# A change to a kernel

A Trainium2 kernel in Tile for eight cores. Each change is traced through the code before it is run; then its result is given, and at the end why.

## The inputs

From the reference program:

~~~python
kernel_name = 'mk_seq_preln_d1_jaxref_r4_1d669d'
~~~

The reference program's inputs, by name, type and shape, before any split over the cores:

~~~text
L0_attn_x: bfloat16 [8, 1024, 256]
L0_attn_ln_g: bfloat16 [256]
L0_attn_ln_b: bfloat16 [256]
L0_attn_W_in: bfloat16 [256, 1024]
L0_attn_conv_w: bfloat16 [512, 1, 4]
L0_attn_conv_b: bfloat16 [512]
L0_attn_W_xproj: bfloat16 [512, 96]
L0_attn_W_dt: bfloat16 [64, 512]
L0_attn_b_dt: bfloat16 [512]
L0_attn_A_log: bfloat16 [512, 16]
L0_attn_D_param: bfloat16 [512]
L0_attn_W_out: bfloat16 [512, 256]
L0_ffn_Wg: bfloat16 [256, 8]
L0_ffn_bg: bfloat16 [8]
L0_ffn_W1: bfloat16 [8, 256, 512]
L0_ffn_b1: bfloat16 [8, 512]
L0_ffn_W2: bfloat16 [8, 512, 256]
L0_ffn_b2: bfloat16 [8, 256]
L0_ffn_gamma: bfloat16 [256]
L0_ffn_beta: bfloat16 [256]
~~~

## The kernel

This version passes the check below.

~~~python
import contextlib
from concourse import mybir
from concourse.masks import make_identity
F = mybir.ActivationFunctionType
A = mybir.AluOpType
BF = mybir.dt.bfloat16
F32 = mybir.dt.float32
ET = mybir.EngineType
TCS = [256, 256, 256, 128, 128]
NCH = len(TCS)
OFF = [sum(TCS[:i]) for i in range(NCH)]
NTS = [t // 128 for t in TCS]
SPU = [512 // t for t in TCS]
UPK = [16 // k for k in SPU]
NUS = [4 * k for k in UPK]
QUICK = [False, False, True, True, True]
GU = [sum(NUS[:i]) for i in range(NCH + 1)]
NST = 16
SEQ = 1024
EPS = 1e-5
def input_shard_spec():
    return {"L0_attn_x": (("core_a", "core_b", "hbm"), None, None)}
def kernel(tc, ins, outs):
    nc = tc.nc
    V, S, P, T = nc.vector, nc.scalar, nc.gpsimd, nc.tensor
    out = outs[0]
    p = {k.replace("L0_", ""): v for k, v in ins.items()}
    x = p["attn_x"]
    events = []
    def at(t, f, *a):
        events.append((t, len(events), f, a))
    with contextlib.ExitStack() as es:
        cst = es.enter_context(tc.sbuf_pool(name="cst", bufs=1))
        sb = es.enter_context(tc.sbuf_pool(name="sb", bufs=2))
        ps = es.enter_context(tc.psum_pool(name="ps", bufs=1))
        def mm():
            return ps.tile([128, 512], F32, name="mm", tag="mm", bufs=3)
        xt = cst.tile([128, 8, 256], BF, name="xt")
        xv = x[0, :, :].rearrange("(b q) d -> q b d", q=128)
        Win = cst.tile([128, 2, 1024], BF, name="Win")
        winv = p["attn_W_in"][:, :].rearrange("(k q) n -> q k n", q=128)
        rows = cst.tile([16, 128], BF, name="rows")
        cwr = sb.tile([1, 2048], BF, name="cwr", tag="dg", bufs=4)
        nk = cst.tile([128, 512], BF, name="nk")
        V.memset(nk[:], -1.0 / 256)
        nc.sync.dma_start(out=xt[:, 0:2, :], in_=xv[:, 0:2, :])
        nc.scalar.dma_start(out=Win[:, :, 0:512], in_=winv[:, :, 0:512])
        nc.sync.dma_start(out=cwr[:], in_=p["attn_conv_w"][:, :, :].rearrange("a b c -> b (a c)"))
        r0 = 0
        rowidx = {}
        for nm, ap, eng in (("g", p["attn_ln_g"], nc.sync), ("b", p["attn_ln_b"], nc.sync), ("cb", p["attn_conv_b"], nc.scalar), ("bdt", p["attn_b_dt"], nc.sync), ("D", p["attn_D_param"], nc.sync)):
            k = ap.shape[0] // 128
            eng.dma_start(out=rows[r0:r0 + k, :], in_=ap[:].rearrange("(k q) -> k q", q=128))
            rowidx[nm] = r0
            r0 += k
        nc.scalar.dma_start(out=Win[:, :, 512:], in_=winv[:, :, 512:])
        Alog = cst.tile([128, 4, NST], BF, name="Alog")
        nc.gpsimd.dma_start(out=Alog[:], in_=p["attn_A_log"][:, :].rearrange("(k q) n -> q k n", q=128))
        Wxp = cst.tile([128, 4, 96], BF, name="Wxp")
        nc.sync.dma_start(out=Wxp[:], in_=p["attn_W_xproj"][:, :].rearrange("(k q) n -> q k n", q=128))
        Wdt = cst.tile([64, 512], BF, name="Wdt")
        nc.sync.dma_start(out=Wdt[:], in_=p["attn_W_dt"][:, :])
        nc.sync.dma_start(out=xt[:, 2:8, :], in_=xv[:, 2:8, :])
        I = cst.tile([128, 128], BF, name="I")
        I2 = cst.tile([128, 128, 2], BF, name="I2")
        ones = cst.tile([1, 128], BF, name="ones")
        mhalf = cst.tile([128, 16], F32, name="mhalf")
        zz = cst.tile([128, 8], F32, name="zz")
        sel = cst.tile([8, 8, 128], BF, name="sel")
        sel1 = cst.tile([8, 8, 128], BF, name="sel1")
        vec = cst.tile([128, 16], F32, name="vec")
        cws = sb.tile([128, 4, 512], BF, name="cws", tag="Cb", bufs=4)
        dD = cst.tile([128, 4, 128], BF, name="dD")
        Wc = [cst.tile([128, 2, 512], BF, name=f"Wc{k}") for k in range(4)]
        u = cst.tile([128, 4, SEQ], BF, name="u")
        z = cst.tile([128, 4, SEQ], BF, name="z")
        dl = cst.tile([128, 4, SEQ], BF, name="dl")
        hT = cst.tile([128, 2, 4 + SEQ], BF, name="hT")
        xr = cst.tile([128, 8, 256], BF, name="xr")
        h = cst.tile([128, 8, 256], BF, name="h")
        Bt = cst.tile([128, 8, 16], BF, name="Bt")
        Aneg = cst.tile([128, 4, NST], F32, name="Aneg")
        bs = cst.tile([128, 8, 6], F32, name="bs")
        mv = cst.tile([128, 8, 2], F32, name="mv")
        q = cst.tile([128, 2, 8], F32, name="q")
        qk = cst.tile([128, 4, 8], F32, name="qk")
        cdram = nc.dram_tensor("cdram", [NST, SEQ], BF)
        st = [dict() for _ in range(NCH)]
        W = {}
        def col(nm, i):
            return vec[:, rowidx[nm] + i:rowidx[nm] + i + 1]
        def consts0():
            V.memset(mhalf[:], -0.5)
            V.memset(zz[:], 0.0)
            V.memset(ones[:], 1.0)
            V.memset(hT[:, :, 0:4], 0.0)
            make_identity(nc, I[:])
        at(-5.0, consts0)
        def warm(n):
            pt = ps.tile([128, 512], F32, name="acc", tag="acc", bufs=1)
            for i in range(n):
                T.matmul(pt[:], lhsT=nk[:, 0:128], rhs=nk[:], start=True, stop=True)
        def vecs():
            pr = mm()
            T.matmul(pr[:, 0:16], lhsT=rows[:, :], rhs=I[:16, :16], start=True, stop=True)
            V.tensor_copy(vec[:], pr[:, 0:16])
        def cwp(k):
            pt = mm()
            T.matmul(pt[:], lhsT=ones[:], rhs=cwr[:].rearrange("o (c k) -> o k c", k=4)[:, k, :], start=True, stop=True)
            S.activation(cws[:, k, :], pt[:], F.Copy)
        def wcmul(i):
            k, kt = i // 2, i % 2
            (P if i in (3, 5) else V).tensor_tensor(Wc[k][:, kt, :], Win[:, kt, 0:512], cws[:, k, :], A.mult)
        def late_loads(after):
            def ld(name, shape, src):
                t = cst.tile(shape, BF, name=name)
                i = nc.sync.dma_start(out=t[:], in_=src)
                tc.add_manual_dep(i.ins, after.ins.name, mybir.DependencyInfo(mybir.DependencyClass.Sync, mybir.DependencyReason.DATA), reason="late load")
                W[name] = t
            ld("b1", [8, 512], p["ffn_b1"][:, :])
            ld("Wout", [128, 4, 256], p["attn_W_out"][:, :].rearrange("(k q) n -> q k n", q=128))
            ld("Wg", [128, 2, 8], p["ffn_Wg"][:, :].rearrange("(k q) n -> q k n", q=128))
            ld("b2", [8, 256], p["ffn_b2"][:, :])
            ld("gam", [128, 256], p["ffn_gamma"][:].rearrange("(a d) -> a d", a=1).broadcast_to([128, 256]))
            ld("bet", [128, 256], p["ffn_beta"][:].rearrange("(a d) -> a d", a=1).broadcast_to([128, 256]))
            ld("bg", [1, 8], p["ffn_bg"][:].rearrange("(a d) -> a d", a=1))
            ld("W1", [128, 8, 2, 512], p["ffn_W1"][:, :, :].rearrange("e (k q) f -> q e k f", q=128))
            ld("W2", [128, 8, 4, 256], p["ffn_W2"][:, :, :].rearrange("e (k q) f -> q e k f", q=128))
        def lateconst():
            V.tensor_copy(I2[:], I[:].rearrange("q (t o) -> q t o", o=1).broadcast_to([128, 128, 2]))
            P.tensor_scalar(sel[:], I[0:8, 0:8].rearrange("q (e o) -> q e o", o=1).broadcast_to([8, 8, 128]), 1.0 / 256, None, A.mult)
            P.tensor_copy(sel1[:], I[0:8, 0:8].rearrange("q (e o) -> q e o", o=1).broadcast_to([8, 8, 128]))
            for k in range(4):
                P.tensor_scalar(dD[:, k, :], I[:], col("D", k), None, A.mult)
        def w1fold(e):
            pt = mm()
            T.matmul(pt[:], lhsT=nk[:, 0:128], rhs=W["W1"][:, e, 0, :], start=True, stop=False)
            T.matmul(pt[:], lhsT=nk[:, 0:128], rhs=W["W1"][:, e, 1, :], start=False, stop=False)
            T.matmul(pt[:], lhsT=sel[:, e, :], rhs=W["b1"][:, :], start=False, stop=True)
            vb = sb.tile([128, 512], BF, name="vb", bufs=2)
            S.activation(vb[:], pt[:], F.Copy)
            return vb
        def w1fold2(e, cell):
            nc.gpsimd.dma_start(out=W["W1"][:, e, :, :], in_=cell[e][:].rearrange("q (o f) -> q o f", o=1).broadcast_to([128, 2, 512]), accum_op=A.add)
        def pstat(lo, hi):
            for b in range(lo, hi):
                V.bn_stats(bs[:, b, :], xt[:, b, :])
            for b in range(lo, hi):
                V.bn_aggr(mv[:, b, :], bs[:, b, :])
            V.tensor_scalar(q[:, 0, lo:hi], mv[:, lo:hi, 1], 1.0 + EPS, EPS * EPS, A.mult, A.add)
            P.tensor_tensor(q[:, 0, lo:hi], q[:, 0, lo:hi], mhalf[:, :hi - lo], A.pow)
        def pq1(lo, hi):
            V.tensor_scalar(q[:, 1, lo:hi], mv[:, lo:hi, 1], EPS, None, A.add)
            P.tensor_tensor(q[:, 1, lo:hi], q[:, 1, lo:hi], mhalf[:, :hi - lo], A.pow)
        def ph(lo, hi):
            V.scalar_tensor_tensor(qk[:, 0, lo:hi], mv[:, lo:hi, 0], -1.0, q[:, 0, lo:hi], A.mult, A.mult)
            for b in range(lo, hi):
                i = V.tensor_scalar(h[:, b, :], xt[:, b, :], q[:, 0, b:b + 1], qk[:, 0, b:b + 1], A.mult, A.add)
            return i
        def pxr(lo, hi):
            V.tensor_scalar(qk[:, 1, lo:hi], q[:, 1, lo:hi], 1.0, None, A.add)
            V.scalar_tensor_tensor(qk[:, 2, lo:hi], mv[:, lo:hi, 0], -1.0, q[:, 1, lo:hi], A.mult, A.mult)
            for b in range(lo, hi):
                V.tensor_scalar(xr[:, b, :], xt[:, b, :], qk[:, 1, b:b + 1], qk[:, 2, b:b + 1], A.mult, A.add)
        def phT(c, cell):
            pt = mm()
            for k in range(2):
                for b in range(2):
                    T.matmul(pt[:, k * 256 + b * 128:k * 256 + (b + 1) * 128], lhsT=h[:, 2 * c + b, k * 128:(k + 1) * 128], rhs=I[:], start=True, stop=True)
            cell["hT", c] = pt
        def phT2(c, cell):
            for k in range(2):
                V.tensor_scalar(hT[:, k, 4 + c * 256:260 + c * 256], cell["hT", c][:, k * 256:(k + 1) * 256], col("g", k), col("b", k), A.mult, A.add)
        def pu(c, kp, cell):
            pt = mm()
            t0 = c * 256
            for kk in range(2):
                k = 2 * kp + kk
                i = 0
                for tap in range(4):
                    for kt in range(2):
                        T.matmul(pt[:, kk * 256:(kk + 1) * 256], lhsT=Wc[tap][:, kt, k * 128:(k + 1) * 128], rhs=hT[:, kt, 1 + tap + t0:257 + tap + t0], start=i == 0, stop=i == 7)
                        i += 1
            cell["u", c, kp] = pt
        def pu2(c, kp, cell, func):
            for kk in range(2):
                k = 2 * kp + kk
                S.activation(u[:, k, c * 256:(c + 1) * 256], cell["u", c, kp][:, kk * 256:(kk + 1) * 256], func, bias=col("cb", k))
        def pz(c, kp, cell):
            pt = mm()
            for kk in range(2):
                k = 2 * kp + kk
                for kt in range(2):
                    T.matmul(pt[:, kk * 256:(kk + 1) * 256], lhsT=Win[:, kt, 512 + k * 128:512 + (k + 1) * 128], rhs=hT[:, kt, 4 + c * 256:260 + c * 256], start=kt == 0, stop=kt == 1)
            cell["z", c, kp] = pt
        def pz2(c, kp, cell, func):
            S.activation(z[:, 2 * kp:2 * kp + 2, c * 256:(c + 1) * 256], cell["z", c, kp][:].rearrange("q (k t) -> q k t", k=2), func)
        def pdbc(c, cell):
            ts = slice(c * 256, (c + 1) * 256)
            pt = mm()
            for k in range(4):
                T.matmul(pt[:96, :256], lhsT=Wxp[:, k, :], rhs=u[:, k, ts], start=k == 0, stop=k == 3)
            pb = mm()
            for b in range(2):
                for k in range(4):
                    T.matmul(pb[:, b * 16:(b + 1) * 16], lhsT=u[:, k, c * 256 + b * 128:c * 256 + (b + 1) * 128], rhs=Wxp[:, k, 64:80], start=k == 0, stop=k == 3)
            cell["dbc", c], cell["pB", c] = pt, pb
        def pdbc2(c, cell):
            ts = slice(c * 256, (c + 1) * 256)
            dbc = sb.tile([96, 256], BF, name="dbc")
            V.tensor_copy(dbc[:], cell["dbc", c][:96, :256])
            V.tensor_copy(Bt[:, 2 * c:2 * c + 2, :], cell["pB", c][:, :32].rearrange("q (b n) -> q b n", n=16))
            cell["dbcs", c] = dbc
            nc.sync.dma_start(out=cdram[:, ts], in_=dbc[80:96, :])
        def pdt(c, kp, cell):
            pt = mm()
            for kk in range(2):
                k = 2 * kp + kk
                T.matmul(pt[:, kk * 256:(kk + 1) * 256], lhsT=Wdt[:, k * 128:(k + 1) * 128], rhs=cell["dbcs", c][0:64, :], start=True, stop=True)
            cell["dt", c, kp] = pt
        def pdt2(c, kp, cell, func):
            for kk in range(2):
                k = 2 * kp + kk
                S.activation(dl[:, k, c * 256:(c + 1) * 256], cell["dt", c, kp][:, kk * 256:(kk + 1) * 256], func, bias=col("bdt", k))
        def aneg():
            S.activation(Aneg[:], Alog[:], F.Exp)
        def aneg2():
            V.tensor_scalar(Aneg[:], Aneg[:], -1.0, None, A.mult)
        def q0(c):
            d = st[c]
            o, n = OFF[c], TCS[c]
            d["du"] = sb.tile([128, 4, 256], BF, name="du", bufs=1)
            d["duT"] = sb.tile([128, 2, 512], BF, name="duT")
            V.tensor_tensor(d["du"][:, :, :n], dl[:, :, o:o + n], u[:, :, o:o + n], A.mult)
        def qT(c, b):
            d = st[c]
            pt = mm()
            for k in range(4):
                T.matmul(pt[:, k * 128:(k + 1) * 128], lhsT=d["du"][:, k, b * 128:(b + 1) * 128], rhs=I[:], start=True, stop=True)
            d["pT", b] = pt
        def qT2(c, b):
            if c == 0 and b == 0:
                V.tensor_copy(st[c]["duT"][:, b, :], st[c]["pT", b][:])
            else:
                S.activation(st[c]["duT"][:, b, :], st[c]["pT", b][:], F.Copy)
        def qg(c, b, lo=0, hi=8):
            if lo == 0:
                st[c].setdefault("dg", {})[b] = sb.tile([128, 8, 128, 2], BF, name="dg", tag="dg", bufs=4)
            V.tensor_tensor(
                st[c]["dg"][b][:, lo:hi], I2[:].rearrange("q t (o l) -> q o t l", o=1).broadcast_to([128, hi - lo, 128, 2]),
                Bt[:, OFF[c] // 128 + b, 2 * lo:2 * hi].rearrange("q (h o l) -> q h o l", o=1, l=2).broadcast_to([128, hi - lo, 128, 2]), A.mult)
        def qa0(c):
            a0 = sb.tile([128, 4, NST], F32, name="a0")
            V.tensor_tensor(a0[:], Aneg[:], dl[:, :, OFF[c]:OFF[c] + 1].broadcast_to([128, 4, NST]), A.mult)
            S.activation(a0[:], a0[:], F.Exp)
            st[c]["a0"] = a0
        def qC(c):
            n = TCS[c]
            w = 2048 // n
            st[c]["Cb"] = []
            for j in range(16 // w):
                t = sb.tile([128, 2048], BF, name="Cb", tag="Cb", bufs=4)
                nc.sync.dma_start(out=t[:].rearrange("q (n t) -> q n t", t=n), in_=cdram[w * j:w * j + w, OFF[c]:OFF[c] + n].rearrange("(a n) t -> a n t", a=1).broadcast_to([128, w, n]))
                st[c]["Cb"].append(t)
        NR = 12
        def un(c, i):
            return i // UPK[c], SPU[c] * (i % UPK[c])
        def sbegin(c):
            d = st[c]
            d["carry"] = sb.tile([128, 4, NST], BF, name="carry")
            d["yz"] = sb.tile([128, 4, 256], BF, name="yz")
            if c == 0:
                pairs = [cst.tile([128, 1024], BF, name=f"rg{i}") for i in range(NR // 2)]
                W["ring"] = [pairs[i // 2][:, i % 2 * 512:i % 2 * 512 + 512] for i in range(NR)]
                for t in pairs:
                    V.memset(t[:].rearrange("q (n t) -> q n t", n=4)[:, :, 0:1], 0.0)
                fl = [xt[:].rearrange("q b d -> q (b d)")[:, i * 1024:(i + 1) * 1024] for i in range(2)]
                fl += [w[:].rearrange("q k c -> q (k c)") for w in Wc] + [Win[:, i, :] for i in range(2)] + [hT[:, i, 0:1024] for i in range(2)]
                W["a34"] = fl + [t[:] for t in pairs]
        def sexp(c, i):
            k, n0 = un(c, i)
            n = TCS[c]
            if c == 3:
                a = W["a34"][i]
                for j in range(4):
                    S.activation(a.rearrange("q (h s t) -> q h s t", h=2, t=128)[:, :, j, 1:], dl[:, k, OFF[c]:OFF[c] + 256].rearrange("q (h t) -> q h t", t=128)[:, :, 1:], F.Exp, scale=Aneg[:, k, n0 + j:n0 + j + 1])
                S.activation(a.rearrange("q (s t) -> q s t", t=128)[:, :, 0:1], zz[:].rearrange("q (n o) -> q n o", o=1), F.Copy)
                return
            a = W["ring"][(GU[c] + i) % NR].rearrange("q (n t) -> q n t", t=n)
            for j in range(SPU[c]):
                S.activation(a[:, j, 1:], dl[:, k, OFF[c] + 1:OFF[c] + n], F.Exp, scale=Aneg[:, k, n0 + j:n0 + j + 1])
        def scorr(c, k):
            st[c]["corr", k] = sb.tile([128, NST], BF, name="corr")
            P.tensor_tensor(st[c]["corr", k][:], st[c]["a0"][:, k, :], st[c - 1]["carry"][:, k, :], A.mult)
        def sm(c, i):
            d = st[c]
            k, n0 = un(c, i)
            m = ps.tile([128, 512], F32, name="m", tag="m", bufs=3)
            ops = []
            for j in range(SPU[c]):
                for b in range(NTS[c]):
                    n = n0 + j
                    ops.append((j * TCS[c] + b * 128, 128, d["duT"][:, b, k * 128:(k + 1) * 128], d["dg"][b][:, n // 2, :, n % 2]))
                if c > 0:
                    ops.append((j * TCS[c], 1, I[:], d["corr", k][:, n0 + j:n0 + j + 1]))
            for jj, (o, wd, lt, rh) in enumerate(ops):
                T.matmul(m[:, o:o + wd], lhsT=lt, rhs=rh, start=jj == 0, stop=jj == len(ops) - 1, skip_group_check=True)
            d["m", i] = m
        def sscan(c, i):
            d = st[c]
            if i % 4 == 0:
                d["s", i // 4] = sb.tile([128, 4, 512], BF, name="s", bufs=3)
            if c < 3:
                V.tensor_tensor_scan(d["s", i // 4][:, i % 4, :], W["ring"][(GU[c] + i) % NR], d["m", i][:], 0.0, A.mult, A.add)
            else:
                V.tensor_tensor_scan(d["s", i // 4][:, i % 4, :], W["a34"][i][:, (c - 3) * 512:(c - 2) * 512], d["m", i][:], 0.0, A.mult, A.add)
        def sr(c, i):
            d = st[c]
            k, n0 = un(c, i)
            n = TCS[c]
            r = sb.tile([128, 512], BF, name="r", bufs=6)
            eng = V if (i % 8 == 5 and c == 0) or (c == NCH - 1 and i in (11, 13, 15)) else P
            o = n0 * n % 2048
            eng.tensor_tensor(r[:], d["s", i // 4][:, i % 4, :], d["Cb"][n0 * n // 2048][:, o:o + 512], A.mult)
            d["r", i] = r
            if i % 4 == 3 and c + 1 < NCH:
                lo = SPU[c] * (i // 4 * 4 % UPK[c])
                P.tensor_copy(d["carry"][:, k, lo:lo + 4 * SPU[c]], d["s", i // 4][:].rearrange("q a (n t) -> q (a n) t", t=n)[:, :, n - 1])
        def sy(c, i):
            d = st[c]
            k, n0 = un(c, i)
            n, g = TCS[c], SPU[c]
            if i % 16 == 0:
                d["y"] = ps.tile([128, 512], F32, name="y", tag="y", bufs=1)
                for e in range(g):
                    T.matmul(d["y"][:, e * n:(e + 1) * n], lhsT=dD[:, k + e, :], rhs=u[:, k + e, OFF[c]:OFF[c] + n], start=e == 0, stop=False, skip_group_check=True)
            for j in range(g):
                T.matmul(d["y"][:, (k % g) * n:(k % g + 1) * n], lhsT=I[:], rhs=d["r", i][:, j * n:(j + 1) * n], start=False, stop=i % 16 == 15 and j == g - 1, skip_group_check=True)
        def syz(c, kp):
            d = st[c]
            n, g = TCS[c], SPU[c]
            V.tensor_tensor(d["yz"][:, g * kp:g * kp + g, :n], d["y"][:].rearrange("q (k t) -> q k t", k=g), z[:, g * kp:g * kp + g, OFF[c]:OFF[c] + n], A.mult)
        def ln_stats(c, src):
            d = st[c]
            NT, n = NTS[c], TCS[c]
            b_ = sb.tile([128, 2, 6], F32, name="bst2")
            m_ = sb.tile([128, 2, 2], F32, name="mv2")
            d["lq"] = sb.tile([128, 2, 2], F32, name="lq")
            d["lm"] = m_
            for b in range(NT):
                V.bn_stats(b_[:, b, :], src(b))
            for b in range(NT):
                V.bn_aggr(m_[:, b, :], b_[:, b, :])
            V.tensor_scalar(d["lq"][:, 0, :NT], m_[:, :NT, 1], EPS, None, A.add)
            P.tensor_tensor(d["lq"][:, 0, :NT], d["lq"][:, 0, :NT], mhalf[:, :NT], A.pow)
        def ln_nb(c):
            d = st[c]
            NT, n = NTS[c], TCS[c]
            V.scalar_tensor_tensor(d["lq"][:, 1, :NT], d["lm"][:, :NT, 0], -1.0, d["lq"][:, 0, :NT], A.mult, A.mult)
        def m1(c):
            d = st[c]
            NT, n = NTS[c], TCS[c]
            pt = mm()
            for b in range(NT):
                o = pt[:, b * 256:(b + 1) * 256]
                for k in range(4):
                    T.matmul(o, lhsT=d["yz"][:, k, b * 128:(b + 1) * 128], rhs=W["Wout"][:, k, :], start=k == 0, stop=False)
                T.matmul(o, lhsT=I[:], rhs=xr[:, OFF[c] // 128 + b, :], start=False, stop=True)
            d["p1"] = pt
        def m1b(c):
            d = st[c]
            NT, n = NTS[c], TCS[c]
            d["x2"] = sb.tile([128, 2, 256], F32, name="x2", bufs=1)
            S.activation(d["x2"][:].rearrange("q b d -> q (b d)")[:, :NT * 256], d["p1"][:, :NT * 256], F.Copy)
        def m2(c):
            d = st[c]
            NT, n = NTS[c], TCS[c]
            ln_nb(c)
            d["xf"] = sb.tile([128, 2, 256], BF, name="xf")
            d["x2b"] = sb.tile([128, 2, 256], BF, name="x2b")
            for b in range(NT):
                if c < NCH - 1:
                    S.activation(d["xf"][:, b, :], d["x2"][:, b, :], F.Identity, scale=d["lq"][:, 0, b:b + 1], bias=d["lq"][:, 1, b:b + 1])
                else:
                    V.tensor_scalar(d["xf"][:, b, :], d["x2"][:, b, :], d["lq"][:, 0, b:b + 1], d["lq"][:, 1, b:b + 1], A.mult, A.add)
            P.tensor_tensor(d["x2b"][:, :NT], d["x2"][:, :NT], W["bet"][:].rearrange("q (o d) -> q o d", o=1).broadcast_to([128, NT, 256]), A.add)
        def m3(c):
            d = st[c]
            NT, n = NTS[c], TCS[c]
            pt = mm()
            for k in range(2):
                for b in range(NT):
                    T.matmul(pt[:, k * n + b * 128:k * n + (b + 1) * 128], lhsT=d["xf"][:, b, k * 128:(k + 1) * 128], rhs=I[:], start=True, stop=True)
            d["p3"] = pt
        def m3b(c):
            d = st[c]
            NT, n = NTS[c], TCS[c]
            d["xfT"] = sb.tile([128, 2, 256], BF, name="xfT")[:, :, :n]
            d["xfp"] = sb.tile([128, 2, 256], BF, name="xfp")[:, :, :n]
            if c < NCH - 1:
                S.activation(d["xfT"], d["p3"][:, :2 * n].rearrange("q (k t) -> q k t", k=2), F.Copy)
            else:
                V.tensor_copy(d["xfT"], d["p3"][:, :2 * n].rearrange("q (k t) -> q k t", k=2))
            S.activation(d["xfp"], d["p3"][:, :2 * n].rearrange("q (k t) -> q k t", k=2), F.Copy, bias=1.0)
        def m4(c):
            d = st[c]
            NT, n = NTS[c], TCS[c]
            pt = mm()
            for b in range(NT):
                for k in range(2):
                    T.matmul(pt[:, b * 8:b * 8 + 8], lhsT=d["xfT"][:, k, b * 128:(b + 1) * 128], rhs=W["Wg"][:, k, :], start=k == 0, stop=False)
                T.matmul(pt[:, b * 8:b * 8 + 8], lhsT=ones[:], rhs=W["bg"][:], start=False, stop=True)
            d["p4"] = pt
        def m4b(c):
            d = st[c]
            NT, n = NTS[c], TCS[c]
            nt = NT
            lg = sb.tile([128, 2, 8], F32, name="lg")[:, :nt]
            top = sb.tile([128, 2, 8], F32, name="top")[:, :nt]
            d["lg"], d["top"] = lg, top
            d["ex"] = sb.tile([128, 2, 8], F32, name="ex")[:, :nt]
            V.tensor_copy(lg, d["p4"][:, :nt * 8].rearrange("q (b e) -> q b e", e=8))
            for b in range(nt):
                V.max(top[:, b, :], lg[:, b, :])
            V.tensor_tensor(d["ex"], lg, top[:, :, 0:1].broadcast_to([128, nt, 8]), A.subtract)
            S.activation(d["ex"], d["ex"], F.Exp)
        def m4c(c):
            d = st[c]
            NT, n = NTS[c], TCS[c]
            nt = NT
            w = sb.tile([128, 2, 8], F32, name="w")[:, :nt]
            sm_ = sb.tile([128, 2, 1], F32, name="sm")[:, :nt]
            d["wb"] = sb.tile([128, 2, 8], BF, name="wb")[:, :nt]
            V.tensor_tensor(w, d["lg"], d["top"][:, :, 1:2].broadcast_to([128, nt, 8]), A.is_ge)
            V.tensor_tensor(w, w, d["ex"], A.mult)
            V.reduce_sum(sm_, w, axis=mybir.AxisListType.X)
            V.reciprocal(sm_, sm_[:])
            V.tensor_tensor(d["wb"], w, sm_.broadcast_to([128, nt, 8]), A.mult)
        def m5(c):
            d = st[c]
            NT, n = NTS[c], TCS[c]
            pw = mm()
            for b in range(NT):
                T.matmul(pw[:8, b * 128:(b + 1) * 128], lhsT=d["wb"][:, b, :], rhs=I[:], start=True, stop=True)
            d["pw"] = pw
        def m5b(c):
            d = st[c]
            NT, n = NTS[c], TCS[c]
            d["wT"] = sb.tile([8, 256], BF, name="wT")[:, :n]
            V.tensor_copy(d["wT"], d["pw"][:8, :n])
            if not QUICK[c]:
                dr = nc.dram_tensor(f"wdram{c}", [8, n], BF)
                nc.sync.dma_start(out=dr[:, :], in_=d["wT"])
                d["wB"] = sb.tile([128, 8, 256], BF, name="wB", bufs=1)[:, :, :n]
                nc.sync.dma_start(out=d["wB"], in_=dr[:, :].rearrange("(o e) t -> o e t", o=1).broadcast_to([128, 8, n]))
        def m6(c):
            d = st[c]
            NT, n = NTS[c], TCS[c]
            d["acc"] = ps.tile([128, 512], F32, name="acc", tag="acc", bufs=1)
            for b in range(NT):
                o = d["acc"][:, b * 256:(b + 1) * 256]
                T.matmul(o, lhsT=d["wT"][:, b * 128:(b + 1) * 128], rhs=W["b2"][:], start=b == 0, stop=False, skip_group_check=True)
                T.matmul(o, lhsT=I[:], rhs=d["xf"][:, b, :], start=False, stop=False, skip_group_check=True)
        def wsel(c, e):
            n, g = TCS[c], SPU[c]
            pt = mm()
            for j in range(g):
                T.matmul(pt[:, j * n:(j + 1) * n], lhsT=sel1[:, e + j, :], rhs=st[c]["wT"], start=True, stop=True)
                st[c]["ws", e + j] = pt[:, j * n:(j + 1) * n]
        def mxe(c, e):
            d = st[c]
            n = TCS[c]
            xe = sb.tile([128, 2, 256], BF, name="xe", bufs=3)
            src = d["ws", e] if QUICK[c] else d["wB"][:, e, :]
            V.tensor_tensor(xe[:, :, :n], d["xfp"], src.rearrange("q (a t) -> q a t", a=1).broadcast_to([128, 2, n]), A.mult)
            d["xe", e] = xe
        def mw1(c, e, fp):
            d = st[c]
            n, g = TCS[c], SPU[c]
            pt = mm() if c < NCH - 1 or e % 2 else ps.tile([128, 512], F32, name="m", tag="m", bufs=3)
            for ff in range(g):
                fi = g * fp + ff
                for kt in range(2):
                    T.matmul(pt[:, ff * n:(ff + 1) * n], lhsT=W["W1"][:, e, kt, fi * 128:(fi + 1) * 128], rhs=d["xe", e][:, kt, :n], start=kt == 0, stop=kt == 1)
            d["ph", e, fp] = pt
        def mrelu(c, e, fp):
            d = st[c]
            hh = sb.tile([128, 512], BF, name="hh", bufs=4)
            if (c == NCH - 1 and e % 2):
                V.tensor_scalar(hh[:], d["ph", e, fp][:], 0.0, None, A.max)
            else:
                S.activation(hh[:], d["ph", e, fp][:], F.Relu)
            d["hh", e, fp] = hh
        def mw2(c, e, fp):
            d = st[c]
            n, g = TCS[c], SPU[c]
            last = e == 7 and fp == 4 // g - 1
            for b in range(NTS[c]):
                for ff in range(g):
                    T.matmul(d["acc"][:, b * 256:(b + 1) * 256], lhsT=d["hh", e, fp][:, ff * n + b * 128:ff * n + (b + 1) * 128], rhs=W["W2"][:, e, g * fp + ff, :], start=False, stop=last and b == NTS[c] - 1 and ff == g - 1, skip_group_check=True)
        def m9(c):
            d = st[c]
            NT, n = NTS[c], TCS[c]
            ln_nb(c)
            o = sb.tile([128, 2, 256], BF, name="o")
            d["o"] = o
            for b in range(NT):
                if c < NCH - 1:
                    S.activation(o[:, b, :], d["acc"][:, b * 256:(b + 1) * 256], F.Identity, scale=d["lq"][:, 0, b:b + 1], bias=d["lq"][:, 1, b:b + 1])
                else:
                    V.tensor_scalar(o[:, b, :], d["acc"][:, b * 256:(b + 1) * 256], d["lq"][:, 0, b:b + 1], d["lq"][:, 1, b:b + 1], A.mult, A.add)
        def m10(c):
            d = st[c]
            NT, n = NTS[c], TCS[c]
            o = d["o"]
            E = P if c < NCH - 1 else V
            E.tensor_tensor(o[:, :NT], o[:, :NT], W["gam"][:].rearrange("q (o d) -> q o d", o=1).broadcast_to([128, NT, 256]), A.mult)
            E.tensor_tensor(o[:, :NT], o[:, :NT], d["x2b"][:, :NT], A.add)
        def gather(c):
            d = st[c]
            NT, n = NTS[c], TCS[c]
            ev = sb.tile([128, 4096], BF, name="ev", bufs=1)[:, :8 * NT * 256].rearrange("q (r f) -> q r f", r=8)
            with tc.collective(replica_groups=[list(range(8))], shared_outs=[ev], sems=1) as cc:
                (recv,) = cc.sems
                cc.remote_dma_broadcast_einops(ev, d["o"][:].rearrange("q b d -> q (b d)")[:, :NT * 256], remote_sem=recv, repeat="R p f -> S p R f")
                cc.wait_inc(recv, 16, acquire=[ev])
            for b in range(NT):
                for hf in range(2 if c == NCH - 1 else 1):
                    w = 8 if c < NCH - 1 else 4
                    (nc.scalar if hf else nc.sync).dma_start(
                        out=out[hf * w:hf * w + w, OFF[c] + b * 128:OFF[c] + (b + 1) * 128, :].rearrange("r q d -> q r d"), in_=ev[:, hf * w:hf * w + w, b * 256:(b + 1) * 256])
        cell = {}
        at(-4.9, warm, 8)
        for k in range(4):
            at(-4.8 + .01 * k, cwp, k)
        at(-4.7, aneg)
        at(-4.6, pstat, 0, 2)
        def phf():
            late_loads(ph(0, 2))
        at(-4.5, phf)
        at(-4.4, vecs)
        at(-4.3, phT, 0, cell)
        at(-4.25, warm, 7)
        at(-3.84, aneg2)
        for i in range(8):
            at(-4.2 + 0.01 * i + (.2 if i > 3 else 0), wcmul, i)
        at(-4.1, phT2, 0, cell)
        at(-3.85, lateconst)
        for kp in range(2):
            at(-3.8 + .2 * kp, pu, 0, kp, cell)
            at(-3.7 + .2 * kp, pu2, 0, kp, cell, F.Silu)
        at(-3.2, pdbc, 0, cell)
        at(-3.15, pdbc2, 0, cell)
        for kp in range(2):
            at(-3.1 + .1 * kp, pdt, 0, kp, cell)
            at(-3.05 + .1 * kp, pdt2, 0, kp, cell, F.Softplus)
        at(-2.9, qC, 0)
        at(-2.8, qg, 0, 0, 0, 8)
        at(-2.8, qg, 0, 1, 0, 3)
        at(-2.7, q0, 0)
        at(0.05, qg, 0, 1, 3, 8)
        for b in range(2):
            at(-2.2 + .02 * b, qT, 0, b)
            at(-2.15 + .02 * b, qT2, 0, b)
        at(-2.1, sbegin, 0)
        U = 1.5
        TT = [U * GU[c] for c in range(NCH + 1)]
        L = U * 32
        for c in range(NCH):
            T0 = TT[c]
            if c > 0:
                at(T0 - 16 * U, sbegin, c)
                for k in range(4):
                    at(T0 + U * (UPK[c] * k - 3.2), scorr, c, k)
            for i in range(NUS[c]):
                t = T0 + U * i
                if c < 4:
                    at(max(t - U * (NR - 1.6), -2.0) if c < 3 else T0 + U * (1.3 * i - 12), sexp, c, i)
                at(max(t - U * 2, -1.9), sm, c, i)
                at(t, sscan, c, i)
                at(t + 0.3, sr, c, i)
                at(t + U * 2.5 + (1.7 if i == 16 else 0.2 if i == 17 else 0), sy, c, i)
                if i % 16 == 15:
                    at(t + U * 2.5 + (2.4 if i == 15 and c < 3 else 1.0), syz, c, i // 16)
        def timeP(c, t):
            at(t, phT, c, cell)
            at(t + 1.2, phT2, c, cell)
            for kp in range(2):
                at(t + 2.6 + 2.4 * kp, pu, c, kp, cell)
                at(t + 8.0 + .01 * kp, pu2, c, kp, cell, F.Silu)
                at(t + 7.2 + 1.4 * kp, pz, c, kp, cell)
                at(t + 8.8 + .2 * kp, pz2, c, kp, cell, F.Silu)
            at(t + 10.5, pdbc, c, cell)
            at(t + 12.0, pdbc2, c, cell)
            for kp in range(2):
                at(t + 13.0 + .5 * kp, pdt, c, kp, cell)
                at(t + 14.2 + .01 * kp, pdt2, c, kp, cell, F.Softplus)
        def timeQ(c, tC):
            at(tC, qC, c)
            T0 = TT[c]
            at(T0 - 12, q0, c)
            for b in range(NTS[c]):
                at(T0 - 10.5 + .3 * b, qT, c, b)
                at(T0 - 9 + .3 * b, qT2, c, b)
                at(T0 - 11 + 3.2 * b, qg, c, b)
            at(T0 - 9.5, qa0, c)
        def z0():
            for kp in range(2):
                pz2(0, kp, cell, F.Silu)
        at(0.1, pstat, 2, 4)
        at(1.6, ph, 2, 4)
        timeP(1, 3.0)
        for kp in range(2):
            at(3.0 + 8.7 + .2 * kp, pz, 0, kp, cell)
            at(3.0 + 9.1 + .2 * kp, pz2, 0, kp, cell, F.Silu)
        at(12.1, pstat, 4, 8)
        at(14.0, ph, 4, 8)
        timeP(2, 24.0)
        timeQ(1, 17.0)
        timeQ(2, TT[1] + 10)
        timeQ(3, TT[2] + 17)
        timeQ(4, TT[3] + 2)
        at(30.0, pq1, 0, 8)
        for b in range(8):
            at(33.0 + U * b, (lambda b=b: pxr(b, b + 1)))
        timeP(3, 2 * L + 1.0)
        for e in range(8):
            t = 22 + 6.5 * e
            def wf(e=e):
                cell[e] = w1fold(e)
            at(t, wf)
            at(t + 2.0, w1fold2, e, cell)
        def timeM(c, t, span):
            last = c == NCH - 1
            g = 0.6 if last else 0.8 if QUICK[c] else 1.0
            at(t, m1, c)
            at(t + .8 * g, m1b, c)
            if last:
                at(t + .5, lambda: ln_stats(c, lambda b: st[c]["p1"][:, b * 256:(b + 1) * 256]))
            else:
                at(t + 3.0, lambda: ln_stats(c, lambda b: st[c]["x2"][:, b, :]))
            t += 0 if last else 1.5
            at(t + 4.0 * g, m2, c)
            at(t + 4.9 * g, m3, c)
            at(t + 5.9 * g, m3b, c)
            at(t + 6.6 * g, m4, c)
            at(t + 7.8 * g, m4b, c)
            at(t + 9.0 * g, m4c, c)
            at(t + 9.7 * g, m5, c)
            at(t + 10.7 * g, m5b, c)
            te = t + (7.9 if last else 13.0 if c == 3 else 12.0 if QUICK[c] else 17.5)
            at(te - 1.3, m6, c)
            for e in range(8):
                s = te + span * e
                if QUICK[c] and e % SPU[c] == 0:
                    at(s - 1.4, wsel, c, e)
                at(s - 1.2, mxe, c, e)
                nf = 4 // SPU[c]
                for fp in range(nf):
                    at(s + fp * span / nf, mw1, c, e, fp)
                    at(s + fp * span / nf + .7, mrelu, c, e, fp)
                    at(s + fp * span / nf + 1.7, mw2, c, e, fp)
            tf = te + 8 * span + (1.0 if last else 2.0)
            at(tf, lambda: ln_stats(c, lambda b: st[c]["acc"][:, b * 256:(b + 1) * 256]))
            at(tf + 2.2 * g, m9, c)
            at(tf + 2.2 * g + (0 if last else 1.5), m10, c)
            return tf + 4.5
        for c in range(NCH):
            tM = TT[c + 1] + U * 2.5 - U + 1.6
            span = [4.2, 3.8, 2.4, 1.2, 1.1][c]
            te = timeM(c, tM, span)
            at(te + (0 if c == NCH - 1 else 2.0), gather, c)
        events.sort(key=lambda e: e[:2])
        with tc.manual_schedule(engines={ET.Activation, ET.DVE, ET.PE, ET.Pool}):
            for _, _, f, a in events:
                f(*a)
~~~

## The check

Each version is built for the chip and then run in the instruction-level simulator with its race detector on. The run must end, and the outputs must be finite and agree with the reference within bounds. A version can fail by a data race, a semaphore race, a deadlock, NaN or inf, wrong values, a read of memory that it has not written, or a refusal by the build. The simulator fills memory that was never written with NaN and refuses most reads of bytes that still belong to an earlier tile. Tile gives a tile its slot at its first write; tiles of one tag take their slots in the order in which the code first writes them, while other ready work may be reordered; a deadlock over slots is found when the kernel is built.

## Change 1, to the kernel above

~~~diff
--- before.py
+++ after.py
@@ -252,8 +252,9 @@
         def qa0(c):
             a0 = sb.tile([128, 4, NST], F32, name="a0")
             V.tensor_tensor(a0[:], Aneg[:], dl[:, :, OFF[c]:OFF[c] + 1].broadcast_to([128, 4, NST]), A.mult)
-            S.activation(a0[:], a0[:], F.Exp)
             st[c]["a0"] = a0
+        def qa1(c):
+            S.activation(st[c]["a0"][:], st[c]["a0"][:], F.Exp)
         def qC(c):
             n = TCS[c]
             w = 2048 // n
@@ -375,7 +376,6 @@
         def m2(c):
             d = st[c]
             NT, n = NTS[c], TCS[c]
-            ln_nb(c)
             d["xf"] = sb.tile([128, 2, 256], BF, name="xf")
             d["x2b"] = sb.tile([128, 2, 256], BF, name="x2b")
             for b in range(NT):
@@ -423,6 +423,8 @@
             for b in range(nt):
                 V.max(top[:, b, :], lg[:, b, :])
             V.tensor_tensor(d["ex"], lg, top[:, :, 0:1].broadcast_to([128, nt, 8]), A.subtract)
+        def m4e(c):
+            d = st[c]
             S.activation(d["ex"], d["ex"], F.Exp)
         def m4c(c):
             d = st[c]
@@ -456,7 +458,8 @@
         def m6(c):
             d = st[c]
             NT, n = NTS[c], TCS[c]
-            d["acc"] = ps.tile([128, 512], F32, name="acc", tag="acc", bufs=1)
+            tag = "acc" if c < NCH - 1 else "y"
+            d["acc"] = ps.tile([128, 512], F32, name=tag, tag=tag, bufs=1)
             for b in range(NT):
                 o = d["acc"][:, b * 256:(b + 1) * 256]
                 T.matmul(o, lhsT=d["wT"][:, b * 128:(b + 1) * 128], rhs=W["b2"][:], start=b == 0, stop=False, skip_group_check=True)
@@ -501,7 +504,6 @@
         def m9(c):
             d = st[c]
             NT, n = NTS[c], TCS[c]
-            ln_nb(c)
             o = sb.tile([128, 2, 256], BF, name="o")
             d["o"] = o
             for b in range(NT):
@@ -579,9 +581,10 @@
                 at(max(t - U * 2, -1.9), sm, c, i)
                 at(t, sscan, c, i)
                 at(t + 0.3, sr, c, i)
-                at(t + U * 2.5 + (1.7 if i == 16 else 0.2 if i == 17 else 0), sy, c, i)
+                lag = U * (3.2 if c < NCH - 1 else max(1.8, 3.3 - .15 * i))
+                at(t + lag + (1.7 if i == 16 else 0.21 if i == 17 else 0), sy, c, i)
                 if i % 16 == 15:
-                    at(t + U * 2.5 + (2.4 if i == 15 and c < 3 else 1.0), syz, c, i // 16)
+                    at(t + lag + (2.4 if i == 15 and c < 3 else 1.4), syz, c, i // 16)
         def timeP(c, t):
             at(t, phT, c, cell)
             at(t + 1.2, phT2, c, cell)
@@ -590,11 +593,11 @@
                 at(t + 8.0 + .01 * kp, pu2, c, kp, cell, F.Silu)
                 at(t + 7.2 + 1.4 * kp, pz, c, kp, cell)
                 at(t + 8.8 + .2 * kp, pz2, c, kp, cell, F.Silu)
-            at(t + 10.5, pdbc, c, cell)
-            at(t + 12.0, pdbc2, c, cell)
+            at(t + 12.3, pdbc, c, cell)
+            at(t + 14.5, pdbc2, c, cell)
             for kp in range(2):
-                at(t + 13.0 + .5 * kp, pdt, c, kp, cell)
-                at(t + 14.2 + .01 * kp, pdt2, c, kp, cell, F.Softplus)
+                at(t + 15.7 + .5 * kp, pdt, c, kp, cell)
+                at(t + 17.5 + .01 * kp, pdt2, c, kp, cell, F.Softplus)
         def timeQ(c, tC):
             at(tC, qC, c)
             T0 = TT[c]
@@ -603,7 +606,8 @@
                 at(T0 - 10.5 + .3 * b, qT, c, b)
                 at(T0 - 9 + .3 * b, qT2, c, b)
                 at(T0 - 11 + 3.2 * b, qg, c, b)
-            at(T0 - 9.5, qa0, c)
+            at(T0 - 10.0, qa0, c)
+            at(T0 - 8.0, qa1, c)
         def z0():
             for kp in range(2):
                 pz2(0, kp, cell, F.Silu)
@@ -616,9 +620,9 @@
         at(12.1, pstat, 4, 8)
         at(14.0, ph, 4, 8)
         timeP(2, 24.0)
-        timeQ(1, 17.0)
+        timeQ(1, 20.0)
         timeQ(2, TT[1] + 10)
-        timeQ(3, TT[2] + 17)
+        timeQ(3, TT[2] + 20)
         timeQ(4, TT[3] + 2)
         at(30.0, pq1, 0, 8)
         for b in range(8):
@@ -630,46 +634,42 @@
                 cell[e] = w1fold(e)
             at(t, wf)
             at(t + 2.0, w1fold2, e, cell)
-        def timeM(c, t, span):
+        def timeM(c, t, dte, span):
             last = c == NCH - 1
-            g = 0.6 if last else 0.8 if QUICK[c] else 1.0
             at(t, m1, c)
-            at(t + .8 * g, m1b, c)
             if last:
                 at(t + .5, lambda: ln_stats(c, lambda b: st[c]["p1"][:, b * 256:(b + 1) * 256]))
+                hops = (.8, 1.8, 2.0, 2.5, 3.0, 3.4, 4.2, 4.5, 5.0, 5.5, 6.0, 6.5)
             else:
-                at(t + 3.0, lambda: ln_stats(c, lambda b: st[c]["x2"][:, b, :]))
-            t += 0 if last else 1.5
-            at(t + 4.0 * g, m2, c)
-            at(t + 4.9 * g, m3, c)
-            at(t + 5.9 * g, m3b, c)
-            at(t + 6.6 * g, m4, c)
-            at(t + 7.8 * g, m4b, c)
-            at(t + 9.0 * g, m4c, c)
-            at(t + 9.7 * g, m5, c)
-            at(t + 10.7 * g, m5b, c)
-            te = t + (7.9 if last else 13.0 if c == 3 else 12.0 if QUICK[c] else 17.5)
-            at(te - 1.3, m6, c)
+                at(t + 3.3, lambda: ln_stats(c, lambda b: st[c]["x2"][:, b, :]))
+                hops = (1.3, 6.3, 7.2, 8.8, 10.0, 11.5, 13.7, 14.6, 17.0, 18.0, 20.0, dte - 1.9)
+                if QUICK[c]:
+                    hops = tuple(.8 * v for v in hops[:-1]) + hops[-1:]
+            for dt, f in zip(hops, (m1b, ln_nb, m2, m3, m3b, m4, m4b, m4e, m4c, m5, m5b, m6)):
+                at(t + dt, f, c)
+            te = t + dte
+            x, y = (1.2, 1.7) if last else (2.0, 2.4)
+            nf = 4 // SPU[c]
             for e in range(8):
                 s = te + span * e
                 if QUICK[c] and e % SPU[c] == 0:
-                    at(s - 1.4, wsel, c, e)
-                at(s - 1.2, mxe, c, e)
-                nf = 4 // SPU[c]
+                    at(s - x - .2, wsel, c, e)
+                at(s - x, mxe, c, e)
                 for fp in range(nf):
                     at(s + fp * span / nf, mw1, c, e, fp)
                     at(s + fp * span / nf + .7, mrelu, c, e, fp)
-                    at(s + fp * span / nf + 1.7, mw2, c, e, fp)
-            tf = te + 8 * span + (1.0 if last else 2.0)
+                    at(s + fp * span / nf + y, mw2, c, e, fp)
+            tf = te + 7 * span + (nf - 1) * span / nf + y + (.6 if last else 2.0)
             at(tf, lambda: ln_stats(c, lambda b: st[c]["acc"][:, b * 256:(b + 1) * 256]))
-            at(tf + 2.2 * g, m9, c)
-            at(tf + 2.2 * g + (0 if last else 1.5), m10, c)
-            return tf + 4.5
+            at(tf + (.5 if last else 2.5), ln_nb, c)
+            at(tf + (.6 if last else 3.2), m9, c)
+            at(tf + (.7 if last else 5.0), m10, c)
+            print("MoE", c, round(t, 1), round(te, 1), round(tf, 1), [round(v, 1) for v in TT])
+            return tf + (1 if last else 7)
         for c in range(NCH):
-            tM = TT[c + 1] + U * 2.5 - U + 1.6
-            span = [4.2, 3.8, 2.4, 1.2, 1.1][c]
-            te = timeM(c, tM, span)
-            at(te + (0 if c == NCH - 1 else 2.0), gather, c)
+            tM = TT[c + 1] - U + U * (3.2 if c < NCH - 1 else 1.8) + 1.4 + (.6 if c == NCH - 1 else 1.2)
+            te = timeM(c, tM, [27.5, 27.5, 18.5, 19.1, 8.0][c], [3.7, 3.2, 2.0, 1.0, 1.1][c])
+            at(te, gather, c)
         events.sort(key=lambda e: e[:2])
         with tc.manual_schedule(engines={ET.Activation, ET.DVE, ET.PE, ET.Pool}):
             for _, _, f, a in events:
~~~

### Trace

**Step 1. Hunks in order.**
- `qa0` loses its Exp; `qa1` does it later on `a0` (tag `a0`, 2 slots).
- `m2` and `m9` lose `ln_nb`, which becomes an event writing `lq[:,1]`.
- `m4b` loses its Exp; `m4e` does it on `ex`.
- `m6` takes PSUM tag `y` for c=4 and `acc` otherwise.
- `sy`/`syz` get a lag of 4.8 (c<4) or 4.95 falling to 2.7 (c=4); tags `y` and `r`.
- `timeP` delays `pdbc`, `pdbc2`, `pdt` and `pdt2` (tag `mm`, 3 slots; `dbc`, `cdram`, `dl`).
- `timeQ` splits qa0/qa1; `qC(1)` moves to 20 and `qC(3)` to TT[2]+20.
- `timeM` and the last loop get new offsets; a `print` is added.

**Step 2. Numbers.** SPU=[2,2,2,4,4], NUS=[32,32,32,16,16], GU=[0,32,64,96,112,128], TT=[0,48,96,144,168,192]. MoE starts t = 53.9, 101.9, 149.9, 173.9, 195.2. te = 81.4, 129.4, 168.4, 193.0, 203.2. With nf=2,2,2,1,1, tf = 113.55, 157.8, 187.8, 204.4, 213.2.

**Step 3. Does every reader still follow its writer?**
- `qa0(1)` 38, `qa1(1)` 40, `scorr(1,0)` 48-4.8=43.2: in order.
- `ln_stats` t+3.3, `ln_nb` t+6.3 (QUICK 5.04), `m2` t+7.2 (5.76). For c=4: .5, 1.8, 2.0. Second norm: tf, tf+2.5, tf+3.2; for the last, tf, +.5, +.6. `ln_nb` reads `d["lq"]` and `d["lm"]`, which the second `ln_stats` has replaced by then, as intended.
- `hops` has twelve entries in both branches, matching twelve functions. `m4b`, `m4e`, `m4c` run at 13.7, 14.6, 17 (last 4.2, 4.5, 5.0).
- `wT` is written by `m5b`: QUICK at t+16, and `wsel` reads it at dte-2.2, which is 16.3 (c=2) and 16.9 (c=3). For c=4 these are 6.0 and 6.6. `m6` is at 16.6, 17.2 and 6.5. The closest gap is 0.3 and has the right sign.
- `m10` at tf+5 precedes `gather` at tf+7 (last: .7 and 1).

**Step 4. Delayed projections.** Inside `timeP`, u is written at t+8, `pdbc` is at 12.3, `pdbc2` 14.5, `pdt` 15.7 and 16.2, `pdt2` 17.5. Consumers: c=1 (t=3) writes `cdram` at 17.5 and `qC(1)` reads at 20. c=2 writes at 38.5 and is read at 58. `timeP(3, 97)` writes at 111.5 and `qC(3)` reads at 116. `dl` is ready at 20.5, 41.5 and 114.5; first uses are `sexp(1,0)` at 32.4, `sexp(2,0)` at 80.4 and `sexp(3,0)` at 126. The reuse of `Win`, `Wc` and `hT` through `a34` starts at 129.9, after `pu`/`pz` of c=3 (at most 105.6). All hold.

**Step 5. Tag `y`, one slot.** c=0: `syz(0,0)` at 22.5+4.8+2.4=29.7; `sy(0,16)` at 24+4.8+1.7=30.5. `sy(0,17)` is at 25.5+4.8+.21=30.51, after 16, so the tile is opened and started before 17 adds to it. With .2 they would have tied; .21 separates them. Chunk boundary: last `syz(c)` at TT-1.5+4.8+1.4 = TT+4.7, next `sy(c+1,0)` at TT+4.8, or +4.95 for c=4. For c=4, t+lag rises by at least 1.275 per unit, so order is kept. `syz(4,0)` is at 190.5+2.7+1.4=194.6, `m1` at 195.2 and `m6(4)` takes the slot at 201.7. The one slot is always given up before the next request.

**Step 6. Tag `acc`, one slot.** `m9(0)` 116.75 against `m6(1)` 127.5; `m9(1)` 161.0 against `m6(2)` 166.5; `m9(2)` 187.8+3.2=191.0 against `m6(3)` 173.9+17.2=191.1. Reversed, this last pair would leave m6 waiting on a release queued later, but the 0.1 is positive. c=3's last `mw2` at 202.4 overlaps c=4's accumulation, which begins at 201.7 in the `y` bank, so neither `start` disturbs the other: the Trainium skill's PSUM page limits a flag's clearing to its own 2 KiB bank.

**Step 7. Tag `mm`, three slots: can a fourth request cycle?**
- `pdbc(2)` takes two at 36.3, released by `pdbc2` at 38.5. `qT(1,0)` at 37.5 is third and `qT(1,1)` at 37.8 fourth. TensorE waits for VectorE's `pdbc2`. VectorE's earlier work is `sscan` at 37.5 (its `sm` at 34.5), `pxr`, `qg` and `qa0` at 38.0; none needs a TensorE instruction after 37.8. It is a stall, not a cycle.
- Around 102: `pu(3,0)` 99.6, `mw1` 101.75, `m1(1)` 101.9, `pu(3,1)` 102.0 is fourth. It waits for ScalarE's relu at 102.45, whose inputs are already issued. At 104.2 `pz` is fourth behind `mw1` of 103.6, freed at 104.3 by ScalarE. ScalarE's `sexp` before that waits on scans whose `sm` is earlier. No cycle.
- 109.15 `mw1`, 109.3 two `pdbc`: three. `m3(1)` 110.7 makes three. `pdt` 112.7, 113.2 and `m4` 113.4 make three, freed from 114.5.
- c=3 with c=4: at 195.2 the `ws` tile, `mw1` e=2 and `p1` are live; e=2 frees at 195.7 before e=3 at 196.0. At 197.7 `ws`, e=4 and `m3` are live; e=5 at 198.0 follows e=4's relu. Three at most.

**Step 8. Other rotating tags.**
- `r`, six slots: at 30.3, units 16 to 20 are live, five.
- `xe`, three: c=3 writes e at te+e-2 and reads at te+e, at most three. `hh`, four: lag 1.7 over steps of at least 1.0, two live.
- `x2b`: c=4 writes at 197.2; c=2 was released at 192.8, while c=3 lasts to 209.4. `xfp(4)` at 198.2, after `xfp(2)` ended at 180.4. `o(4)` at 213.8, after gather(2) at 194.8.
- `Cb`: `qC(1)` at 20 brings four live; `qC(2)` at 58 follows `sr(0,31)` at 46.8.
- `wB` (one slot): reads end 105.3, next load 121.9. `x2` (one slot): c=3 ends 179.66, c=4 starts 196.

**Step 9. New operands and names.** Split functions issue the same instructions on the same engines. `x, y` in `timeM` are local; the outer `x` is not used there. `print` uses a string and plain numbers only. No tile grew.

**Step 10. Weighing.** Every moved writer still precedes its readers, and every one-slot PSUM tag is released before its next request. The `mm` overcommitments resolve forward. The riskiest access is `m6(3)` at 191.1 on the `acc` slot, closed by `at(tf + (.6 if last else 3.2), m9, c)` at 191.0. The forecast is a pass; what risk remains is a slot cycle through `mm`.

Verdict before the run: it passes the check (chance of passing: 87 in 100).

### Result

The version passed the check.

## Why change 1 passed

A near version deadlocked:

~~~text
concourse.bass_interp.DeadlockException: Deadlock detected!
Tile y_3257 (needed by I-3258, InstMatmult from kernel.py::337) is waiting for a slot of tag 'y' (without tag= or offset=, a tile's tag is its name) of pool 'ps' (bufs=1); all of that tag's slots are held by y_2804.
If the tiles on a line above must be live at the same time, raise bufs= for their tag or give some of them another tag.
Core 0, ins I-3259, InstMatmult from kernel.py::337 deadlocked waiting for instruction I-3258, InstMatmult from kernel.py::337 to start in instruction I-3259
[cut]
~~~

From that version to this one:

~~~diff
--- before.py
+++ after.py
@@ -582,5 +582,5 @@
                 at(t, sscan, c, i)
                 at(t + 0.3, sr, c, i)
-                lag = U * (3.2 if c < NCH - 1 else 1.8)
+                lag = U * (3.2 if c < NCH - 1 else max(1.8, 3.3 - .15 * i))
                 at(t + lag + (1.7 if i == 16 else 0.21 if i == 17 else 0), sy, c, i)
                 if i % 16 == 15:
~~~

The deciding place is the one-slot PSUM tag `y`, where chunk 3 hands over to chunk 4. With TT[4]=168, chunk 3's last unit has t=166.5, so its last `sy` is at 171.3 and its `syz`, the last reader, at 172.7. Under `lag = U * (... max(1.8, 3.3 - .15 * i))`, `sy(4,0)` comes at 168+4.95=172.95, after both. The margin is 0.25.

The near version had a flat 1.8 there, which puts `sy(4,0)` at 168+2.7=170.7. That precedes `sy(3,15)` at 171.3. TensorE would then stop at the first matmul of a new `y` tile, while the old tile still needs a matmul queued behind it on the same engine. The message fits: `y_3257`, needed by an `InstMatmult`, waits for tag `y` (bufs=1), held by `y_2804`. It does not name the chunks, but the line that differs moves only chunk 4's `sy` events (its `syz` keeps its time), and the one tile that chunk 4 opens in `sy` follows chunk 3's, so they are 3 and 4.

The lag falls to 1.8 from i=10, so `syz(4,0)` stays at 194.6. The deciding rule, one slot released only after its last reader where, as here, that read is the tile's last use, comes from the code (`bufs=1`, with TensorE's order fixed by `manual_schedule`) and the message.

On a chip. No chip run of this version is shown, and a pass in the simulator leaves that open.

The trace in hindsight. The forecast was right. Step 5 decided it: "next `sy(c+1,0)` at TT+4.8, or +4.95 for c=4" against the last `syz` at TT+4.7. Step 10 named another place as riskiest, `m6(3)` at 191.1 after `m9(2)` at 191.0. That margin of 0.1 is real. It is smaller than the 0.25 on `y` from chunk 3 to chunk 4 and equal to the 0.1 on `y` at the earlier chunk boundaries (TT+4.7 against TT+4.8), though the near version broke on `y`. Step 7 tried selected moments of tag `mm` rather than every one; the clean run settles that doubt for this schedule in the simulator.

To carry over. When a lag changes for one chunk in a time-sorted schedule, compare the next chunk's first write of each one-slot tag with the previous chunk's last accumulating matmul and last reader, in numbers.
